# A change to a kernel

A Trainium2 kernel in raw Bass. Each change is traced through the code before it is run; then its result is given, and at the end why.

## The inputs

From the reference program:

~~~python
kernel_name = 'mk_cond_resid_d4_seqx_r2_8e0f27'
~~~

The reference program's inputs, by name, type and shape:

~~~text
x: float32 [4, 1024, 512]
cond_1024: float32 [4, 512]
L0_cond_Wx: float32 [512, 512]
L0_cond_Wh: float32 [512, 512]
L0_cond_b: float32 [512]
L1_cond_conv_b: float32 [512]
L1_cond_Wp: float32 [512, 128]
L1_cond_bp: float32 [128]
L1_cond_Ws: float32 [512, 64]
L1_cond_bs: float32 [64]
L1_cond_A_log: float32 [64]
L1_cond_dt_log: float32 [64]
L1_cond_Wo: float32 [64, 512]
L1_cond_bo: float32 [512]
L2_cond_Wx: float32 [512, 2048]
L2_cond_Wh: float32 [512, 2048]
L2_cond_b: float32 [2048]
L3_cond_base_layer: float32 [512, 512]
L3_cond_w1: float32 [512, 512]
L3_cond_b1: float32 [512]
L3_cond_w2: float32 [512, 8192]
L3_cond_b2: float32 [8192]
L3_cond_ln_g: float32 [512]
L3_cond_ln_b: float32 [512]
~~~

## The kernel

This version passes the check below. Parts that the changes do not touch are left out, as marked.

~~~python
import numpy as np
import concourse.bass as bass
from concourse import mybir
from contextlib import ExitStack
F32 = mybir.dt.float32
F16 = mybir.dt.float16
U32 = mybir.dt.uint32
ALU = mybir.AluOpType
ACT = mybir.ActivationFunctionType
AX = mybir.AxisListType
RMAX = bass.bass_isa.ReduceOp.max
P = 128
NB, T, D = 4, 1024, 512
CT = 32
NCH = T // CT
TOK = NB * CT
KB = D // P
QC = 32
NQ = P // QC
G = 4
GB = G * KB
NS = 64
TAPS = 4
RANK = 8
LN_EPS = 1e-5
H_SCALE = 4096.0
R_SCALE = 8192.0
NH = 2
HB = KB // NH
HG = G * HB
HW = HG * QC
LO = 16
XS = 2 * LO
PIECES = [(0, 12), (12, 24), (24, 30), (30, 32)]
W2C = 1024
W2R = 2 * D * RANK // W2C
DP = W2C // NQ // RANK
XT_STEP = 0
OUT_STEPS = [1, 2, 3, 11]
SSM_STEP = 4
L0_STEP = 7
SCAN_STEP = 11
WO_STEP = 12
L2_STEP = 14
L2_MM = 4
L2_ALL = GB * KB
def l2_last_step(g):
    return L2_STEP + (KB * KB * (g + 1) - 1) // L2_MM
def chunk_work(i):
    return dict(rnn=0 <= i < NCH, l0=i + 1 < NCH, l0_after=i + 2 < NCH, mid=1 <= i <= NCH, lstm=2 <= i <= NCH + 1, out=3 <= i <= NCH + 2)
FIRST_FULL, LAST_FULL = 3, NCH - 4
assert (LAST_FULL + 1 - FIRST_FULL) % 2 == 0
HEAD = list(range(0, FIRST_FULL))
TAIL = list(range(LAST_FULL + 1, NCH + 3))
def resid_stack_kernel(nc, x, cond, l0_Wx, l0_Wh, l0_b, conv_b, Wp, bp, Ws, bs, A_log, dt_log, Wo, bo,
                       l2_Wx, l2_Wh, l2_b, base, w1, b1, w2, b2, ln_g, ln_b, out):
    ctx = ExitStack()
    with ctx:
        def sb(name, shape, dt=F32):
            return ctx.enter_context(nc.sbuf_tensor(name, shape, dt))
        def pb(name):
            return ctx.enter_context(nc.psum_tensor(name, [P, 512], F32))
        def sem(name):
            return ctx.enter_context(nc.semaphore(name))
        stage = sb("stage", [P, 5 * 2048])
        def reuse(at):
            return stage[:, at * KB * TOK:(at + 1) * KB * TOK]
# ... lines 68 to 97 left out
        def hidden(v):
            return v.rearrange("p (b t n) -> p b t n", b=KB, t=CT)
        HALO = TAPS - 1
        xrow = sb("x_rows", [P, D])
        xT = [sb("xT_0", [P, KB, CT, NB])[:, :, :, :], hidden(reuse(0))]
        xr = [sb("rnn_in_0", [P, KB, CT, NB])[:, :, :, :], hidden(reuse(1))]
        hr = sb("rnn_h", [P, KB, CT, NB])
        x1T = [sb(f"x1T_{e}", [P, KB, HALO + CT, NB]) for e in range(2)]
        x2 = sb("x2", [P, KB, CT, NB])
        x2s = [sb("x2_scaled_0", [P, KB, CT, NB])[:, :, :, :], hidden(reuse(2))]
        xl = [sb(f"lstm_in_{e}", [P, CT, GB, NB]) for e in range(2)]
        hl = sb("lstm_h_scaled", [P, KB, CT, NB])
        x3s = [sb("x3_scaled_0", [P, KB, CT, NB])[:, :, :, :], hidden(reuse(8))]
# ... lines 111 to 113 left out
        r_s1 = sb("rnn_sum1", [P, KB, NB])
        r_s2 = sb("rnn_sum2", [P, KB, NB])
# ... lines 116 to 157 left out
        arrive = sem("engines_arrived")
        x_arrived = sem("x_arrived")
        go = {e: sem(f"go_{e}") for e in ("pe", "act", "vec", "pool")}
        names = [f"{n}{h}" for h in range(NH) for n in ("lstm_mm", "lstm_summed", "lstm_gated", "lstm_cell", "lstm_tanhc",
                                                        "lstm_h_ready", "lstm_in_ready")]
        names += ["rnn_mm", "rnn_summed", "rnn_tanh", "rnn_h_ready", "vec_done", "pool_done", "act_done",
                  "tap_ready", "xT_mm", "xT_ready", "l0_mm", "l0_ready", "conv_ready", "ssm_mm", "ssm_out", "exp_ready", "recip_ready",
                  "den_ready", "drive_ready", "scan_ready", "y_ready", "wo_mm", "wo_out", "x2_scaled",
                  "x2_ready", "l2_mm", "l2_ready", "out_mm", "out_ready", "out_stored"]
        S = {n: sem(n) for n in names}
        nums = sorted(s.num for s in S.values())
        assert nums == list(range(nums[0], nums[0] + len(nums)))
        chunk_sems = range(nums[0], nums[-1] + 1)
        block = ctx.enter_context(nc.Block())
        def rows(w):
            return w.rearrange("(k p) n -> p k n", p=P)
        def column(v):
            return v.rearrange("(k p) -> p k", p=P)
        def pipeline(eng, body):
            for i in HEAD:
                body(i, i % 2, i, chunk_work(i))
            with eng.Fori(FIRST_FULL, LAST_FULL + 1, 2) as i:
                for h in range(2):
                    body(i + h, (FIRST_FULL + h) % 2, None, chunk_work(FIRST_FULL + h))
            for i in TAIL:
                body(i, i % 2, i, chunk_work(i))
        def meet(eng, name):
            eng.drain().then_inc(arrive, 1)
            eng.wait_ge(go[name], 1)
            eng.sem_clear(go[name])
        @block.sync
        def _(sp):
# ... lines 190 to 228 left out
                                f = P * a + DP * q
                                sp.dma_start(dst[:, n, f:f + DP], xw[QC * q + n:QC * q + n + 1, half * (W2R // 2) + a, :, :]
                                             ).then_inc(d_xab, 16)
            def body(i, _par, _known, w):
                if w["l0_after"]:
                    sp.wait_ge(S["xT_mm"], 1)
                    sp.dma_start(xrow[:, :], x_v[i + 2]).then_inc(x_arrived, 16)
                if w["out"]:
                    sp.wait_ge(S["out_ready"], 1)
                    for n in range(NB):
                        sp.dma_start(out_v[i - 3, n], orow[CT * n:CT * (n + 1), :]).then_inc(S["out_stored"], 16)
                    sp.wait_ge(S["out_stored"], 16 * NB)
                if w["l0_after"]:
                    sp.wait_ge(x_arrived, 16)
                    sp.sem_clear(x_arrived)
                sp.wait_ge(arrive, 4)
                sp.sem_clear(chunk_sems)
                sp.sem_clear(arrive)
                for e in go.values():
                    sp.sem_inc(e, 1)
            sp.wait_ge(q_pe, PE_X0)
            sp.dma_start(xrow[:, :], x_v[1]).then_inc(x_arrived, 16)
            sp.wait_ge(x_arrived, 16)
            sp.sem_clear(x_arrived)
            sp.wait_ge(arrive, 4)
            sp.sem_clear(arrive)
            for e in go.values():
# ... lines 256 to 258 left out
        def _(pool):
            nc.gpsimd.memset(ident[:, :], 0.0).then_inc(q_id, 1)
            pool.wait_ge(q_id, 1)
            nc.gpsimd.affine_select(out=ident[:, :], in_=ident[:, :], compare_op=ALU.not_equal, fill=1.0, base=0,
                                    pattern=[[-1, P]], channel_multiplier=1).then_inc(q_id, 1)
            pool.wait_ge(q_vec, 1)
            nc.gpsimd.partition_all_reduce(wmaxa[:, 0:1], wmax[:, 0:1], P, RMAX).then_inc(q_pool, 1)
            pool.wait_ge(q_vec, V_LMAX)
            nc.gpsimd.partition_all_reduce(wmaxa[:, 1:2], wmax[:, 1:2], P, RMAX).then_inc(q_pool, 1)
            meet(pool, "pool")
            def body(_i, par, known, w):
                n = [0]
                def step(ins):
                    n[0] += 1
                    ins.then_inc(S["pool_done"], 1)
                    pool.wait_ge(S["pool_done"], n[0])
                Q = nc.gpsimd
                def fill(s):
                    for h in range(NH):
                        if s >= 2:
                            pool.wait_ge(S[f"lstm_summed{h}"], s - 1)
                        Q.tensor_copy(tr[h][s % 2][:, :, XS:XS + NB],
                                      xl[par][:, s, h * HG:(h + 1) * HG, :]).then_inc(S[f"lstm_in_ready{h}"], 1)
                def convolve(b):
                    pool.wait_ge(S["tap_ready"], TAPS * (b + 1))
                    for k in range(1, TAPS):
                        ins = Q.tensor_tensor(conv[:, b, :, :], conv[:, b, :, :], taps[k - 1][:, b, :, :], ALU.add)
                        if k < TAPS - 1:
                            step(ins)
                    ins.then_inc(S["conv_ready"], 1)
                def series(c, last=False):
                    step(Q.tensor_scalar(pol_b, pol_a, c, None, ALU.add))
                    step(Q.tensor_tensor(pol_a, pol_b, sr if last else qr, ALU.mult))
                def residuals(a, z):
                    ts = slice(a, z)
                    if w["rnn"]:
                        pool.wait_ge(S["rnn_tanh"], z)
                        step(Q.tensor_tensor(x1T[par][:, :, HALO + a:HALO + z, :], xT[par][:, :, ts, :], hr[:, :, ts, :], ALU.add))
                    if w["lstm"]:
                        for h in range(NH):
                            pool.wait_ge(S[f"lstm_h_ready{h}"], z)
                        step(Q.tensor_tensor(x3s[par][:, :, ts, :], x2s[par][:, :, ts, :], hl[:, :, ts, :], ALU.add))
                if known == 2:
                    step(Q.tensor_tensor(xl[par][:, 0, :, :], xl[par][:, 0, :, :],
                                         h0l[:, :, :, :, :].rearrange("p h g b n -> p (h g b) n"), ALU.add))
# ... lines 304 to 306 left out
                for s in range(CT):
                    if w["lstm"] and s + 2 < CT:
                        fill(s + 2)
                    if w["mid"]:
                        if 1 <= s <= KB:
                            convolve(s - 1)
                        if s == SSM_STEP + 3:
                            pool.wait_ge(S["exp_ready"], 1)
                            Q.tensor_scalar(den[:, :], ez[:, :], 2.0, None, ALU.add).then_inc(S["den_ready"], 1)
                            step(Q.tensor_scalar(drive[:, :], uu[:, :], spt[:, 1:2], None, ALU.mult))
                            pool.wait_ge(S["recip_ready"], 1)
                            step(Q.tensor_tensor(sr[:, :], ez[:, :], rden[:, :], ALU.mult))
                            step(Q.tensor_tensor(qr[:, :], sr[:, :], sr[:, :], ALU.mult))
# ... lines 320 to 323 left out
                        if s == SSM_STEP + 5:
# ... lines 325 to 328 left out
                            step(Q.tensor_tensor(bt[:, :], pol_b, zmax[:, :], ALU.add))
                            Q.tensor_tensor(drive[:, :], drive[:, :], bt[:, :], ALU.mult).then_inc(S["drive_ready"], 1)
                        if s == SCAN_STEP + 1:
                            pool.wait_ge(S["scan_ready"], 1)
                            Q.tensor_tensor(y[:, :], states[:, :, :].rearrange("p t n -> p (t n)"), ct[:, :], ALU.mult
                                            ).then_inc(S["y_ready"], 1)
                        if s == WO_STEP + 1:
                            pool.wait_ge(S["wo_out"], KB)
                            Q.tensor_tensor(x2[:, :, :, :], x2[:, :, :, :], x1T[1 - par][:, :, HALO:HALO + CT, :], ALU.add
                                            ).then_inc(S["x2_ready"], 1)
                    if w["rnn"] and w["mid"] and s == WO_STEP:
                        step(Q.tensor_copy(x1T[par][:, :, 0:HALO, :], x1T[1 - par][:, :, CT:CT + HALO, :]))
                    for a, z in PIECES:
                        if s == z:
                            residuals(a, z)
                if w["rnn"] or w["lstm"]:
                    residuals(*PIECES[-1])
                meet(pool, "pool")
            pipeline(pool, body)
        @block.scalar
        def _(act):
            act.wait_ge(q_pe, PE_X0)
            nc.scalar.activation(xT[0].rearrange("p b t n -> p b n t"),
                                 psX[:, :].rearrange("p (b n t) -> p b n t", b=KB, n=NB), ACT.Identity).then_inc(q_act, 1)
            act.wait_ge(q_pe, PE_X0 + KB)
            for m in range(KB):
                nc.scalar.activation(xr[0][:, m, :, :], psI[:, TOK * m:TOK * (m + 1)].rearrange("p (t n) -> p t n", n=NB),
                                     ACT.Identity, bias=b_rnn[:, m:m + 1]).then_inc(q_act, 1)
            act.wait_ge(d_small, 16 * 13)
            nc.scalar.activation(spw[:, 0, :], ab[:, :], ACT.Abs).then_inc(q_act, 1)
            act.wait_ge(q_act, A_XR0 + 1)
            nc.scalar.activation(spw[:, 1, :], spw[:, 0, :], ACT.Exp, scale=-1.0).then_inc(q_act, 1)
            act.wait_ge(q_vec, V_LNVAR)
            nc.scalar.activation(stat[:, 3:4], stat[:, 2:3], ACT.Sqrt).then_inc(q_act, 1)
            act.wait_ge(d_ln, 16 * (2 + NB * (2 + NQ)))
            act.wait_ge(q_pe, PE_W1 + KB)
            for m in range(KB):
                nc.scalar.activation(hmT[:, m, :], psB[:, NB * m:NB * (m + 1)], ACT.Gelu, bias=b1T[:, m:m + 1]).then_inc(q_act, 1)
            meet(act, "act")
            A = nc.scalar
            def body(_i, par, _known, w):
                def gates(h, s):
                    act.wait_ge(S[f"lstm_summed{h}"], s + 1)
                    A.activation(gate[h][:, :, :].rearrange("p g q -> p (g q)"), arg[h][:, :, :].rearrange("p g n -> p (g n)"),
                                 ACT.Tanh, scale=unscale[:, 1:2]).then_inc(S[f"lstm_gated{h}"], 1)
                def tanh_cell(h, s):
                    act.wait_ge(S[f"lstm_cell{h}"], s + 1)
                    A.activation(tc[h][:, :], cell[h][:, :], ACT.Tanh, scale=0.5).then_inc(S[f"lstm_tanhc{h}"], 1)
                for s in range(CT):
                    if w["lstm"]:
                        gates(0, s)
                        tanh_cell(0, s)
                        gates(1, s)
                        tanh_cell(1, s)
                    if w["rnn"]:
                        act.wait_ge(S["rnn_summed"], s + 1)
                        A.activation(hr[:, :, s, :], r_s2[:, :, :], ACT.Tanh).then_inc(S["rnn_tanh"], 1)
                    if w["l0"]:
                        if s == XT_STEP + 1:
                            act.wait_ge(S["xT_mm"], 1)
                            A.activation(xT[1 - par].rearrange("p b t n -> p b n t"),
                                         psX[:, :].rearrange("p (b n t) -> p b n t", b=KB, n=NB),
                                         ACT.Identity).then_inc(S["xT_ready"], 1)
                        if s == L0_STEP + KB:
                            act.wait_ge(S["l0_mm"], 1)
                            for m in range(KB):
                                A.activation(xr[1 - par][:, m, :, :],
                                             psI[:, TOK * m:TOK * (m + 1)].rearrange("p (t n) -> p t n", n=NB),
                                             ACT.Identity, bias=b_rnn[:, m:m + 1]).then_inc(S["l0_ready"], 1)
                    if w["mid"]:
                        if s < KB:
# ... lines 400 to 402 left out
                                             bias=b_conv[:, s:s + 1] if k == 0 else 0.0).then_inc(S["tap_ready"], 1)
                        if s == WO_STEP + 1:
                            act.wait_ge(S["x2_ready"], 1)
                            A.activation(x2s[1 - par], x2[:, :, :, :], ACT.Copy, scale=2 * H_SCALE).then_inc(S["x2_scaled"], 1)
                        if s == SSM_STEP + 3:
                            act.wait_ge(S["ssm_mm"], 1)
                            A.activation(zabs[:, :], psS[0:NS, 0:TOK], ACT.Abs, bias=b_B[:, :]).then_inc(S["act_done"], 1)
                            A.activation(uu[:, :], psS[0:NS, 2 * TOK:3 * TOK], ACT.Identity, bias=b_u[:, :]).then_inc(S["ssm_out"], 1)
                            act.wait_ge(S["act_done"], 1)
                            A.activation(ez[:, :], zabs[:, :], ACT.Exp, scale=-1.0).then_inc(S["exp_ready"], 1)
                            A.activation(zmax[:, :], psS[0:NS, 0:TOK], ACT.Relu, bias=b_B[:, :]).then_inc(S["ssm_out"], 1)
                            A.activation(ct[:, :], psS[0:NS, TOK:2 * TOK], ACT.Tanh, bias=b_C[:, :]).then_inc(S["ssm_out"], 1)
                        if s == WO_STEP:
                            act.wait_ge(S["wo_mm"], 1)
                            for b in range(KB):
                                A.activation(x2[:, b, :, :], psX[:, TOK * b:TOK * (b + 1)].rearrange("p (t n) -> p t n", n=NB),
                                             ACT.Identity, bias=b_out[:, b:b + 1]).then_inc(S["wo_out"], 1)
                        for g in range(G):
                            if s == l2_last_step(g) + 1:
                                act.wait_ge(S["l2_mm"], g + 1)
                                ps = (psA, psB)[g % 2]
                                for b in range(KB):
                                    h, hb = b // HB, b % HB
                                    A.activation(
                                        xl[1 - par][:, :, h * HG + g * HB + hb, :],
                                        ps[:, TOK * b:TOK * (b + 1)].rearrange("p (t n) -> p t n", n=NB), ACT.Identity,
                                        bias=b_lsc[:, h, g, hb:hb + 1],
                                        scale=xscale[:, g // (G - 1):g // (G - 1) + 1]).then_inc(S["l2_ready"], 1)
                    if w["out"] and s == OUT_STEPS[-1] + 1:
                        act.wait_ge(S["out_mm"], 1)
                        A.activation(orow[:, :], psOut[:, :], ACT.Copy, scale=0.5 / H_SCALE).then_inc(S["out_ready"], 1)
                meet(act, "act")
            pipeline(act, body)
        @block.vector
        def _(vec):
            n = [0]
            def prep(ins, wait=True):
                n[0] += 1
                ins.then_inc(q_vec, 1)
                if wait:
                    vec.wait_ge(q_vec, n[0])
            V = nc.vector
# ... lines 445 to 447 left out
            def scales(e, hs):
                prep(V.tensor_scalar(wpow[:, e:e + 1], wmaxa[:, e:e + 1], 1e-18, None, ALU.max))
                prep(V.tensor_scalar(wpow[:, e:e + 1].bitcast(U32), wpow[:, e:e + 1].bitcast(U32), 0x7F800000, None, ALU.bitwise_and))
                prep(V.tensor_scalar(wscale[:, e:e + 1].bitcast(U32), wpow[:, e:e + 1].bitcast(U32), 0x7F800000, None, ALU.bitwise_xor))
                prep(V.tensor_scalar(wscale[:, e:e + 1], wscale[:, e:e + 1], 4096.0, None, ALU.mult))
                prep(V.tensor_scalar(unscale[:, e:e + 1], wpow[:, e:e + 1], 0.5 / 4096.0 / hs, None, ALU.mult))
# ... lines 454 to 537 left out
                assert n[0] == V_LAYER + u + 1, n[0]
            prep(V.tensor_tensor(xr[0][:, :, 0, :], xr[0][:, :, 0, :], h0r[:, :, :], ALU.add))
            meet(vec, "vec")
            def body(_i, par, _known, w):
                n = [0]
                def mark(ins):
                    n[0] += 1
                    ins.then_inc(S["vec_done"], 1)
                    return n[0]
                def half(t, h):
                    return t[:, h * HB:(h + 1) * HB]
                def transpose(h, s):
                    vec.wait_ge(S[f"lstm_mm{h}"], s + 1)
                    return mark(V.transpose(tr[h][s % 2][:, :, 0:QC], psL[h][:, 0:HW].rearrange("p (g c) -> p g c", c=QC)))
                def reduce(h, s, at):
                    vec.wait_ge(S[f"lstm_in_ready{h}"], s + 1)
                    vec.wait_ge(S["vec_done"], at)
                    three = tr[h][s % 2][:, :, :].rearrange("p g (s n) -> p g s n", n=NB)[:, :, 0:XS // NB + 1:LO // NB, :]
                    V.tensor_reduce(arg[h][:, :, :], three.rearrange("p g s n -> p g n s"), AX.X, ALU.add
                                    ).then_inc(S[f"lstm_summed{h}"], 1)
                def parts(h, s):
                    vec.wait_ge(S[f"lstm_gated{h}"], s + 1)
                    mark(V.scalar_tensor_tensor(out=c_f[h][:, :], in0=gate[h][:, 1, :], scalar=1.0, in1=cell[h][:, :],
                                                op0=ALU.add, op1=ALU.mult))
                    return mark(V.scalar_tensor_tensor(out=c_i[h][:, :], in0=gate[h][:, 0, :], scalar=1.0, in1=gate[h][:, 3, :],
                                                       op0=ALU.add, op1=ALU.mult))
                def new_cell(h, at):
                    vec.wait_ge(S["vec_done"], at)
                    V.scalar_tensor_tensor(out=cell[h][:, :], in0=c_f[h][:, :], scalar=0.5, in1=c_i[h][:, :],
                                           op0=ALU.mult, op1=ALU.add).then_inc(S[f"lstm_cell{h}"], 1)
                def out_gate(h):
                    return mark(V.tensor_scalar(o_s[h][:, :], gate[h][:, 2, :], 1.0, H_SCALE, ALU.add, ALU.mult))
                def new_h(h, s, o_at):
                    vec.wait_ge(S[f"lstm_tanhc{h}"], s + 1)
                    vec.wait_ge(S["vec_done"], o_at)
                    o3 = o_s[h][:, :].rearrange("p (b n) -> p b n", b=HB)
                    t3 = tc[h][:, :].rearrange("p (b n) -> p b n", b=HB)
                    mark(V.tensor_tensor(half(hl, h)[:, :, s, :], o3, t3, ALU.mult))
                    return mark(V.tensor_tensor(half(hls, h)[:, :, 0:NB], o3, t3, ALU.mult))
                def lo_part(h, s, at):
                    vec.wait_ge(S["vec_done"], at)
                    V.tensor_tensor(half(hls, h)[:, :, LO:LO + NB], half(hl, h)[:, :, s, :], half(hls, h)[:, :, 0:NB], ALU.subtract
                                    ).then_inc(S[f"lstm_h_ready{h}"], 1)
                def rnn_sum1(s):
                    vec.wait_ge(S["rnn_mm"], s + 1)
                    return mark(V.scalar_tensor_tensor(out=r_s1[:, :, :], in0=ps_rnn[:, :, 0, :], scalar=unscale[:, 0:1],
                                                       in1=xr[par][:, :, s, :], op0=ALU.mult, op1=ALU.add))
                def rnn_sum2(at):
                    vec.wait_ge(S["vec_done"], at)
                    V.scalar_tensor_tensor(out=r_s2[:, :, :], in0=ps_rnn[:, :, 1, :], scalar=unscale[:, 0:1],
                                           in1=r_s1[:, :, :], op0=ALU.mult, op1=ALU.add).then_inc(S["rnn_summed"], 1)
                for s in range(CT):
                    if w["lstm"]:
                        at = transpose(0, s)
                        reduce(0, s, at)
                        t_at = transpose(1, s)
# ... lines 594 to 599 left out
                        at = parts(1, s)
                        new_cell(1, at)
                        o_at = out_gate(1)
                    if w["rnn"]:
                        r_at = rnn_sum1(s)
                    if w["lstm"]:
                        at = new_h(1, s, o_at)
                    if w["rnn"]:
                        rnn_sum2(r_at)
                    if w["lstm"]:
                        lo_part(1, s, at)
                    if w["rnn"]:
                        vec.wait_ge(S["rnn_tanh"], s + 1)
                        at = mark(V.tensor_scalar(hrs[:, :, 0, :], hr[:, :, s, :], R_SCALE, None, ALU.mult))
                        vec.wait_ge(S["vec_done"], at)
                        V.scalar_tensor_tensor(out=hrs[:, :, 1, :], in0=hr[:, :, s, :], scalar=R_SCALE, in1=hrs[:, :, 0, :],
                                               op0=ALU.mult, op1=ALU.subtract).then_inc(S["rnn_h_ready"], 1)
                    if w["mid"]:
                        if s == SSM_STEP + 3:
                            vec.wait_ge(S["den_ready"], 1)
                            V.reciprocal(rden[:, :], den[:, :]).then_inc(S["recip_ready"], 1)
                        if s == SCAN_STEP:
                            vec.wait_ge(S["drive_ready"], 1)
                            dv = drive[:, :].rearrange("p (t n) -> p t n", n=NB)
                            for b in range(NB):
                                at = mark(V.tensor_tensor_scan(states[:, :, b], decay[:, :], dv[:, :, b], st0[:, b:b + 1], ALU.mult, ALU.add))
                            vec.wait_ge(S["vec_done"], at)
                            V.tensor_copy(st0[:, :], states[:, CT - 1, :]).then_inc(S["scan_ready"], 1)
                meet(vec, "vec")
            pipeline(vec, body)
        @block.tensor
        def _(pe):
            mm = nc.tensor.matmul
            pe.wait_ge(d_rnnw, 16 * (3 + NB))
            for m in range(KB):
                for k in range(KB):
# ... lines 636 to 666 left out
            for q in range(W2R):
# ... lines 668 to 675 left out
                last.then_inc(q_pe, 1)
            pe.wait_ge(d_xab, 16 * 2 * NQ * NB * (W2R // 2))
            pe.wait_ge(q_vec, V_XW)
            for u in range(NB * KB):
                if u >= 2:
                    pe.wait_ge(q_vec, V_LAYER + u - 1)
                w_ = xab[:, u // KB, P * (u % KB):P * (u % KB + 1)]
                mm((psA, psB)[u % 2][:, :], w_, xbb[:, u // KB, :], start=True, stop=True).then_inc(q_pe, 1)
            meet(pe, "pe")
            def body(_i, par, _known, w):
                for s in range(CT):
                    if w["lstm"]:
                        def products(h, k, parts=(0, 1)):
                            for e in parts:
                                for j in range(NQ):
                                    ins = mm(psL[h][QC * j:QC * j + LO + NB, 0:HW], hls[:, k, :], whl[:, k, h, e, j, :],
                                             start=(k == 0 and e == 0), stop=(k == KB - 1 and e == 1), tile_position=(0, QC * j))
                            return ins
                        if s > 0:
                            pe.wait_ge(S["lstm_h_ready0"], s)
                        products(0, 0)
                        products(0, 1)
                        products(1, 0, (0,))
                        if s > 0:
                            pe.wait_ge(S["lstm_h_ready1"], s)
                        products(0, 2)
                        products(0, 3).then_inc(S["lstm_mm0"], 1)
                        products(1, 0, (1,))
                        products(1, 1)
                        products(1, 2)
                        products(1, 3).then_inc(S["lstm_mm1"], 1)
                    if w["rnn"]:
                        if s > 0:
                            pe.wait_ge(S["rnn_h_ready"], s)
                        for m in range(KB):
                            for k in range(KB):
# ... lines 712 to 715 left out
                        last.then_inc(S["rnn_mm"], 1)
                    if w["out"] and s in OUT_STEPS:
                        k = OUT_STEPS.index(s)
                        for n in range(NB):
                            last = mm(psOut[CT * n:CT * (n + 1), :], x3s[1 - par][:, k, :, n], layer[:, n, k, :],
                                      start=(k == 0), stop=(k == KB - 1), tile_position=(0, CT * n))
                        if k == KB - 1:
                            last.then_inc(S["out_mm"], 1)
                    if w["l0"] and s == XT_STEP:
                        for b in range(KB):
                            last = x_transpose(mm, xrow, psX, ident, b)
                        last.then_inc(S["xT_mm"], 1)
                    if w["mid"] and SSM_STEP <= s < SSM_STEP + 3:
                        c = s - SSM_STEP
                        if c == 0:
                            pe.wait_ge(S["conv_ready"], KB)
                        for k in range(KB):
                            w_ = wp[:, k, NS * c:NS * (c + 1)] if c < 2 else ws[:, k, :]
                            r_ = conv[:, k, :, :] if c < 2 else x1T[1 - par][:, k, HALO:HALO + CT, :]
                            last = mm(psS[0:NS, TOK * c:TOK * (c + 1)], w_, r_.rearrange("p t n -> p (t n)"),
                                      start=(k == 0), stop=(k == KB - 1))
                        if c == 2:
                            last.then_inc(S["ssm_mm"], 1)
                    if w["l0"] and L0_STEP <= s < L0_STEP + KB:
                        if s == L0_STEP:
                            pe.wait_ge(S["xT_ready"], 1)
                        for k in range(KB):
                            last = rnn_in(mm, wxr, xT[1 - par], psI, s - L0_STEP, k)
                        if s == L0_STEP + KB - 1:
                            last.then_inc(S["l0_mm"], 1)
                    if w["mid"] and s == WO_STEP:
                        pe.wait_ge(S["y_ready"], 1)
                        for b in range(KB):
                            w_ = wo[:, P * b:P * (b + 1)]
                            last = mm(psX[:, TOK * b:TOK * (b + 1)], w_, y[:, :], start=True, stop=True)
                        last.then_inc(S["wo_mm"], 1)
                    if w["mid"] and s >= L2_STEP:
                        for u in range(L2_MM * (s - L2_STEP), min(L2_MM * (s - L2_STEP + 1), L2_ALL)):
                            g, b, k = u // (KB * KB), u // KB % KB, u % KB
                            if u == 0:
                                pe.wait_ge(S["x2_ready"], 1)
                                if w["l0"]:
                                    pe.wait_ge(S["l0_ready"], KB)
                            if g >= 2 and b == 0 and k == 0:
                                pe.wait_ge(S["l2_ready"], KB * (g - 1))
                            w_ = wxl[:, k, g * D + P * b:g * D + P * (b + 1)]
                            last = mm((psA, psB)[g % 2][:, TOK * b:TOK * (b + 1)], w_, x2[:, k, :, :].rearrange("p t n -> p (t n)"),
                                      start=(k == 0), stop=(k == KB - 1))
                            if b == KB - 1 and k == KB - 1:
                                last.then_inc(S["l2_mm"], 1)
                meet(pe, "pe")
            pipeline(pe, body)
def x_transpose(mm, xrow, psX, ident, b):
    w_ = xrow[:, P * b:P * (b + 1)]
    return mm(psX[:, TOK * b:TOK * (b + 1)], w_, ident[:, :], start=True, stop=True)
def rnn_in(mm, wxr, xT, psI, m, k):
    w_ = wxr[:, k, P * m:P * (m + 1)]
    return mm(psI[:, TOK * m:TOK * (m + 1)], w_, xT[:, k, :, :].rearrange("p t n -> p (t n)"),
              start=(k == 0), stop=(k == KB - 1))
# ... lines 775 to 788 left out
V_RSPLIT = 1 + 5 + 2 * KB * KB
V_LMAX = V_RSPLIT + 8 + 1
V_SPLIT = V_LMAX + 7 + 5 * KB * G
V_DECAY = V_SPLIT + 1 + G + G + 1 + 13 + 4
V_LNVAR = V_DECAY + 6
V_AE = V_LNVAR + 4
V_AET = V_AE + 1
V_XW = V_AET + W2R * NQ
V_LAYER = V_XW + KB
PE_X0 = 1
PE_H0 = PE_X0 + KB + 1
PE_AET = PE_H0 + 1
PE_W1 = PE_AET
PE_W2 = PE_W1 + KB
PE_LAYER = PE_W2 + W2R
# ... lines 804 to 806 left out
A_SQRT = A_EXP0 + 1
A_GELU = A_SQRT + KB
_INS = ['x', 'cond_1024', 'L0_cond_Wx', 'L0_cond_Wh', 'L0_cond_b', 'L1_cond_conv_b', 'L1_cond_Wp', 'L1_cond_bp',
# ... lines 810 to 812 left out
def kernel(**inputs):
# ... lines 814 to 817 left out
    for name in _INS:
        a = np.ascontiguousarray(inputs[name])
        arrays[f"in_{name}"] = a
        args.append(nc.dram_tensor(f"in_{name}", a.shape, mybir.dt.from_np(a.dtype), kind="ExternalInput").ap())
    out = nc.dram_tensor("out_0", (NB, T, D), F32, kind="ExternalOutput").ap()
# ... lines 823 to 826 left out
~~~

## The check

Each version is built for the chip and then run in the instruction-level simulator with its race detector on. The run must end, and the outputs must be finite and agree with the reference within bounds. A version can fail by a data race, a semaphore race, a deadlock, NaN or inf, wrong values, a read of memory that it has not written, or a refusal by the build. The simulator fills memory that was never written with NaN and refuses most reads of bytes that still belong to an earlier tile.

## Change 1, to the kernel above

~~~diff
--- before.py
+++ after.py
@@ -39,16 +39,18 @@
 OUT_STEPS = [1, 2, 3, 11]
 SSM_STEP = 4
 L0_STEP = 7
-SCAN_STEP = 11
+SCAN_STEP = 10
 WO_STEP = 12
+ARRIVE_STEP = 20
 L2_STEP = 14
 L2_MM = 4
 L2_ALL = GB * KB
 def l2_last_step(g):
     return L2_STEP + (KB * KB * (g + 1) - 1) // L2_MM
 def chunk_work(i):
-    return dict(rnn=0 <= i < NCH, l0=i + 1 < NCH, l0_after=i + 2 < NCH, mid=1 <= i <= NCH, lstm=2 <= i <= NCH + 1, out=3 <= i <= NCH + 2)
-FIRST_FULL, LAST_FULL = 3, NCH - 4
+    return dict(rnn=0 <= i < NCH, l0=i >= 0 and i + 1 < NCH, l0_after=i >= 0 and i + 2 < NCH, mid=1 <= i <= NCH,
+                lstm=2 <= i <= NCH + 1, out=3 <= i <= NCH + 2)
+FIRST_FULL, LAST_FULL = 4, NCH - 3
 assert (LAST_FULL + 1 - FIRST_FULL) % 2 == 0
 HEAD = list(range(0, FIRST_FULL))
 TAIL = list(range(LAST_FULL + 1, NCH + 3))
@@ -162,12 +164,14 @@
                                                         "lstm_h_ready", "lstm_in_ready")]
         names += ["rnn_mm", "rnn_summed", "rnn_tanh", "rnn_h_ready", "vec_done", "pool_done", "act_done",
                   "tap_ready", "xT_mm", "xT_ready", "l0_mm", "l0_ready", "conv_ready", "ssm_mm", "ssm_out", "exp_ready", "recip_ready",
-                  "den_ready", "drive_ready", "scan_ready", "y_ready", "wo_mm", "wo_out", "x2_scaled",
-                  "x2_ready", "l2_mm", "l2_ready", "out_mm", "out_ready", "out_stored"]
-        S = {n: sem(n) for n in names}
-        nums = sorted(s.num for s in S.values())
-        assert nums == list(range(nums[0], nums[0] + len(nums)))
-        chunk_sems = range(nums[0], nums[-1] + 1)
+                  "den_ready", "drive_ready", "scan_ready", "y_ready", "wo_mm", "wo_out",
+                  "x2_ready", "l2_mm", "l2_ready", "out_mm", "out_ready", "out_stored", "x1_ready", "x3_ready", "next_x_arrived"]
+        sets = [{n: sem(f"{n}_{e}") for n in names} for e in range(2)]
+        set_range = []
+        for e in range(2):
+            nums = sorted(s.num for s in sets[e].values())
+            assert nums == list(range(nums[0], nums[0] + len(nums)))
+            set_range.append(range(nums[0], nums[-1] + 1))
         block = ctx.enter_context(nc.Block())
         def rows(w):
             return w.rearrange("(k p) n -> p k n", p=P)
@@ -175,14 +179,17 @@
             return v.rearrange("(k p) -> p k", p=P)
         def pipeline(eng, body):
             for i in HEAD:
-                body(i, i % 2, i, chunk_work(i))
-            with eng.Fori(FIRST_FULL, LAST_FULL + 1, 2) as i:
+                body(i, i % 2, i, chunk_work(i), chunk_work(i - 1))
+            with eng.Fori(FIRST_FULL, LAST_FULL, 2) as i:
                 for h in range(2):
-                    body(i + h, (FIRST_FULL + h) % 2, None, chunk_work(FIRST_FULL + h))
+                    body(i + h, (FIRST_FULL + h) % 2, None, chunk_work(FIRST_FULL + h), chunk_work(FIRST_FULL + 1))
             for i in TAIL:
-                body(i, i % 2, i, chunk_work(i))
+                body(i, i % 2, i, chunk_work(i), chunk_work(i - 1))
         def meet(eng, name):
             eng.drain().then_inc(arrive, 1)
+            eng.wait_ge(go[name], 1)
+            eng.sem_clear(go[name])
+        def next_chunk(eng, name):
             eng.wait_ge(go[name], 1)
             eng.sem_clear(go[name])
         @block.sync
@@ -229,27 +236,24 @@
                                 f = P * a + DP * q
                                 sp.dma_start(dst[:, n, f:f + DP], xw[QC * q + n:QC * q + n + 1, half * (W2R // 2) + a, :, :]
                                              ).then_inc(d_xab, 16)
-            def body(i, _par, _known, w):
+            def body(i, par, _known, w, _p):
+                S = sets[par]
                 if w["l0_after"]:
                     sp.wait_ge(S["xT_mm"], 1)
-                    sp.dma_start(xrow[:, :], x_v[i + 2]).then_inc(x_arrived, 16)
+                    sp.dma_start(xrow[:, :], x_v[i + 2]).then_inc(S["next_x_arrived"], 16)
                 if w["out"]:
                     sp.wait_ge(S["out_ready"], 1)
                     for n in range(NB):
                         sp.dma_start(out_v[i - 3, n], orow[CT * n:CT * (n + 1), :]).then_inc(S["out_stored"], 16)
                     sp.wait_ge(S["out_stored"], 16 * NB)
-                if w["l0_after"]:
-                    sp.wait_ge(x_arrived, 16)
-                    sp.sem_clear(x_arrived)
                 sp.wait_ge(arrive, 4)
-                sp.sem_clear(chunk_sems)
+                sp.sem_clear(set_range[1 - par])
                 sp.sem_clear(arrive)
                 for e in go.values():
                     sp.sem_inc(e, 1)
             sp.wait_ge(q_pe, PE_X0)
             sp.dma_start(xrow[:, :], x_v[1]).then_inc(x_arrived, 16)
             sp.wait_ge(x_arrived, 16)
-            sp.sem_clear(x_arrived)
             sp.wait_ge(arrive, 4)
             sp.sem_clear(arrive)
             for e in go.values():
@@ -266,7 +270,8 @@
             pool.wait_ge(q_vec, V_LMAX)
             nc.gpsimd.partition_all_reduce(wmaxa[:, 1:2], wmax[:, 1:2], P, RMAX).then_inc(q_pool, 1)
             meet(pool, "pool")
-            def body(_i, par, known, w):
+            def body(_i, par, known, w, p):
+                S, S_last = sets[par], sets[1 - par]
                 n = [0]
                 def step(ins):
                     n[0] += 1
@@ -277,6 +282,8 @@
                     for h in range(NH):
                         if s >= 2:
                             pool.wait_ge(S[f"lstm_summed{h}"], s - 1)
+                        elif p["lstm"]:
+                            pool.wait_ge(S_last[f"lstm_summed{h}"], CT - 1 + s)
                         Q.tensor_copy(tr[h][s % 2][:, :, XS:XS + NB],
                                       xl[par][:, s, h * HG:(h + 1) * HG, :]).then_inc(S[f"lstm_in_ready{h}"], 1)
                 def convolve(b):
@@ -293,11 +300,15 @@
                     ts = slice(a, z)
                     if w["rnn"]:
                         pool.wait_ge(S["rnn_tanh"], z)
-                        step(Q.tensor_tensor(x1T[par][:, :, HALO + a:HALO + z, :], xT[par][:, :, ts, :], hr[:, :, ts, :], ALU.add))
+                        Q.tensor_tensor(x1T[par][:, :, HALO + a:HALO + z, :], xT[par][:, :, ts, :], hr[:, :, ts, :], ALU.add
+                                        ).then_inc(S["x1_ready"], 1)
                     if w["lstm"]:
                         for h in range(NH):
                             pool.wait_ge(S[f"lstm_h_ready{h}"], z)
-                        step(Q.tensor_tensor(x3s[par][:, :, ts, :], x2s[par][:, :, ts, :], hl[:, :, ts, :], ALU.add))
+                        Q.tensor_tensor(x3s[par][:, :, ts, :], x2s[par][:, :, ts, :], hl[:, :, ts, :], ALU.add
+                                        ).then_inc(S["x3_ready"], 1)
+                if w["lstm"]:
+                    pool.wait_ge(S_last["l2_ready"], GB)
                 if known == 2:
                     step(Q.tensor_tensor(xl[par][:, 0, :, :], xl[par][:, 0, :, :],
                                          h0l[:, :, :, :, :].rearrange("p h g b n -> p (h g b) n"), ALU.add))
@@ -307,6 +318,8 @@
                 for s in range(CT):
                     if w["lstm"] and s + 2 < CT:
                         fill(s + 2)
+                    if s == ARRIVE_STEP:
+                        pool.sem_inc(arrive, 1)
                     if w["mid"]:
                         if 1 <= s <= KB:
                             convolve(s - 1)
@@ -337,13 +350,14 @@
                             Q.tensor_tensor(x2[:, :, :, :], x2[:, :, :, :], x1T[1 - par][:, :, HALO:HALO + CT, :], ALU.add
                                             ).then_inc(S["x2_ready"], 1)
                     if w["rnn"] and w["mid"] and s == WO_STEP:
+                        pool.wait_ge(S_last["x1_ready"], len(PIECES))
                         step(Q.tensor_copy(x1T[par][:, :, 0:HALO, :], x1T[1 - par][:, :, CT:CT + HALO, :]))
                     for a, z in PIECES:
                         if s == z:
                             residuals(a, z)
                 if w["rnn"] or w["lstm"]:
                     residuals(*PIECES[-1])
-                meet(pool, "pool")
+                next_chunk(pool, "pool")
             pipeline(pool, body)
         @block.scalar
         def _(act):
@@ -366,7 +380,8 @@
                 nc.scalar.activation(hmT[:, m, :], psB[:, NB * m:NB * (m + 1)], ACT.Gelu, bias=b1T[:, m:m + 1]).then_inc(q_act, 1)
             meet(act, "act")
             A = nc.scalar
-            def body(_i, par, _known, w):
+            def body(_i, par, _known, w, p):
+                S, S_last = sets[par], sets[1 - par]
                 def gates(h, s):
                     act.wait_ge(S[f"lstm_summed{h}"], s + 1)
                     A.activation(gate[h][:, :, :].rearrange("p g q -> p (g q)"), arg[h][:, :, :].rearrange("p g n -> p (g n)"),
@@ -380,9 +395,13 @@
                         tanh_cell(0, s)
                         gates(1, s)
                         tanh_cell(1, s)
+                    if s == 0 and p["rnn"]:
+                        act.wait_ge(S_last["x1_ready"], len(PIECES))
                     if w["rnn"]:
                         act.wait_ge(S["rnn_summed"], s + 1)
                         A.activation(hr[:, :, s, :], r_s2[:, :, :], ACT.Tanh).then_inc(S["rnn_tanh"], 1)
+                    if s == ARRIVE_STEP:
+                        act.sem_inc(arrive, 1)
                     if w["l0"]:
                         if s == XT_STEP + 1:
                             act.wait_ge(S["xT_mm"], 1)
@@ -403,7 +422,7 @@
                                              bias=b_conv[:, s:s + 1] if k == 0 else 0.0).then_inc(S["tap_ready"], 1)
                         if s == WO_STEP + 1:
                             act.wait_ge(S["x2_ready"], 1)
-                            A.activation(x2s[1 - par], x2[:, :, :, :], ACT.Copy, scale=2 * H_SCALE).then_inc(S["x2_scaled"], 1)
+                            A.activation(x2s[1 - par], x2[:, :, :, :], ACT.Copy, scale=2 * H_SCALE)
                         if s == SSM_STEP + 3:
                             act.wait_ge(S["ssm_mm"], 1)
                             A.activation(zabs[:, :], psS[0:NS, 0:TOK], ACT.Abs, bias=b_B[:, :]).then_inc(S["act_done"], 1)
@@ -430,8 +449,10 @@
                                         scale=xscale[:, g // (G - 1):g // (G - 1) + 1]).then_inc(S["l2_ready"], 1)
                     if w["out"] and s == OUT_STEPS[-1] + 1:
                         act.wait_ge(S["out_mm"], 1)
+                        if p["out"]:
+                            act.wait_ge(S_last["out_stored"], 16 * NB)
                         A.activation(orow[:, :], psOut[:, :], ACT.Copy, scale=0.5 / H_SCALE).then_inc(S["out_ready"], 1)
-                meet(act, "act")
+                next_chunk(act, "act")
             pipeline(act, body)
         @block.vector
         def _(vec):
@@ -538,7 +559,8 @@
                 assert n[0] == V_LAYER + u + 1, n[0]
             prep(V.tensor_tensor(xr[0][:, :, 0, :], xr[0][:, :, 0, :], h0r[:, :, :], ALU.add))
             meet(vec, "vec")
-            def body(_i, par, _known, w):
+            def body(_i, par, _known, w, p):
+                S, S_last = sets[par], sets[1 - par]
                 n = [0]
                 def mark(ins):
                     n[0] += 1
@@ -579,6 +601,8 @@
                     V.tensor_tensor(half(hls, h)[:, :, LO:LO + NB], half(hl, h)[:, :, s, :], half(hls, h)[:, :, 0:NB], ALU.subtract
                                     ).then_inc(S[f"lstm_h_ready{h}"], 1)
                 def rnn_sum1(s):
+                    if s == 0 and p["l0"]:
+                        vec.wait_ge(S_last["l0_ready"], KB)
                     vec.wait_ge(S["rnn_mm"], s + 1)
                     return mark(V.scalar_tensor_tensor(out=r_s1[:, :, :], in0=ps_rnn[:, :, 0, :], scalar=unscale[:, 0:1],
                                                        in1=xr[par][:, :, s, :], op0=ALU.mult, op1=ALU.add))
@@ -587,6 +611,8 @@
                     V.scalar_tensor_tensor(out=r_s2[:, :, :], in0=ps_rnn[:, :, 1, :], scalar=unscale[:, 0:1],
                                            in1=r_s1[:, :, :], op0=ALU.mult, op1=ALU.add).then_inc(S["rnn_summed"], 1)
                 for s in range(CT):
+                    if s == ARRIVE_STEP:
+                        vec.sem_inc(arrive, 1)
                     if w["lstm"]:
                         at = transpose(0, s)
                         reduce(0, s, at)
@@ -600,15 +626,10 @@
                         at = parts(1, s)
                         new_cell(1, at)
                         o_at = out_gate(1)
-                    if w["rnn"]:
-                        r_at = rnn_sum1(s)
-                    if w["lstm"]:
                         at = new_h(1, s, o_at)
-                    if w["rnn"]:
-                        rnn_sum2(r_at)
-                    if w["lstm"]:
                         lo_part(1, s, at)
                     if w["rnn"]:
+                        rnn_sum2(rnn_sum1(s))
                         vec.wait_ge(S["rnn_tanh"], s + 1)
                         at = mark(V.tensor_scalar(hrs[:, :, 0, :], hr[:, :, s, :], R_SCALE, None, ALU.mult))
                         vec.wait_ge(S["vec_done"], at)
@@ -625,7 +646,7 @@
                                 at = mark(V.tensor_tensor_scan(states[:, :, b], decay[:, :], dv[:, :, b], st0[:, b:b + 1], ALU.mult, ALU.add))
                             vec.wait_ge(S["vec_done"], at)
                             V.tensor_copy(st0[:, :], states[:, CT - 1, :]).then_inc(S["scan_ready"], 1)
-                meet(vec, "vec")
+                next_chunk(vec, "vec")
             pipeline(vec, body)
         @block.tensor
         def _(pe):
@@ -682,8 +703,11 @@
                 w_ = xab[:, u // KB, P * (u % KB):P * (u % KB + 1)]
                 mm((psA, psB)[u % 2][:, :], w_, xbb[:, u // KB, :], start=True, stop=True).then_inc(q_pe, 1)
             meet(pe, "pe")
-            def body(_i, par, _known, w):
+            def body(_i, par, _known, w, p):
+                S, S_last = sets[par], sets[1 - par]
                 for s in range(CT):
+                    if s == ARRIVE_STEP:
+                        pe.sem_inc(arrive, 1)
                     if w["lstm"]:
                         def products(h, k, parts=(0, 1)):
                             for e in parts:
@@ -691,21 +715,26 @@
                                     ins = mm(psL[h][QC * j:QC * j + LO + NB, 0:HW], hls[:, k, :], whl[:, k, h, e, j, :],
                                              start=(k == 0 and e == 0), stop=(k == KB - 1 and e == 1), tile_position=(0, QC * j))
                             return ins
-                        if s > 0:
+                        if s == 0 and p["lstm"]:
+                            pe.wait_ge(S_last["lstm_h_ready0"], CT)
+                        elif s > 0:
                             pe.wait_ge(S["lstm_h_ready0"], s)
                         products(0, 0)
                         products(0, 1)
-                        products(1, 0, (0,))
-                        if s > 0:
+                        products(1, 0)
+                        if s == 0 and p["lstm"]:
+                            pe.wait_ge(S_last["lstm_h_ready1"], CT)
+                        elif s > 0:
                             pe.wait_ge(S["lstm_h_ready1"], s)
                         products(0, 2)
                         products(0, 3).then_inc(S["lstm_mm0"], 1)
-                        products(1, 0, (1,))
                         products(1, 1)
                         products(1, 2)
                         products(1, 3).then_inc(S["lstm_mm1"], 1)
                     if w["rnn"]:
-                        if s > 0:
+                        if s == 0 and p["rnn"]:
+                            pe.wait_ge(S_last["rnn_h_ready"], CT)
+                        elif s > 0:
                             pe.wait_ge(S["rnn_h_ready"], s)
                         for m in range(KB):
                             for k in range(KB):
@@ -716,17 +745,25 @@
                         last.then_inc(S["rnn_mm"], 1)
                     if w["out"] and s in OUT_STEPS:
                         k = OUT_STEPS.index(s)
+                        if k == 0:
+                            pe.wait_ge(S_last["x3_ready"], len(PIECES))
+                            if p["out"]:
+                                pe.wait_ge(S_last["out_ready"], 1)
                         for n in range(NB):
                             last = mm(psOut[CT * n:CT * (n + 1), :], x3s[1 - par][:, k, :, n], layer[:, n, k, :],
                                       start=(k == 0), stop=(k == KB - 1), tile_position=(0, CT * n))
                         if k == KB - 1:
                             last.then_inc(S["out_mm"], 1)
                     if w["l0"] and s == XT_STEP:
+                        if p["l0_after"]:
+                            pe.wait_ge(S_last["next_x_arrived"], 16)
                         for b in range(KB):
                             last = x_transpose(mm, xrow, psX, ident, b)
                         last.then_inc(S["xT_mm"], 1)
                     if w["mid"] and SSM_STEP <= s < SSM_STEP + 3:
-                        c = s - SSM_STEP
+                        c = (2, 0, 1)[s - SSM_STEP]
+                        if c == 2:
+                            pe.wait_ge(S_last["x1_ready"], len(PIECES))
                         if c == 0:
                             pe.wait_ge(S["conv_ready"], KB)
                         for k in range(KB):
@@ -734,11 +771,13 @@
                             r_ = conv[:, k, :, :] if c < 2 else x1T[1 - par][:, k, HALO:HALO + CT, :]
                             last = mm(psS[0:NS, TOK * c:TOK * (c + 1)], w_, r_.rearrange("p t n -> p (t n)"),
                                       start=(k == 0), stop=(k == KB - 1))
-                        if c == 2:
+                        if c == 1:
                             last.then_inc(S["ssm_mm"], 1)
                     if w["l0"] and L0_STEP <= s < L0_STEP + KB:
                         if s == L0_STEP:
                             pe.wait_ge(S["xT_ready"], 1)
+                            if p["mid"]:
+                                pe.wait_ge(S_last["l2_ready"], GB)
                         for k in range(KB):
                             last = rnn_in(mm, wxr, xT[1 - par], psI, s - L0_STEP, k)
                         if s == L0_STEP + KB - 1:
@@ -754,6 +793,8 @@
                             g, b, k = u // (KB * KB), u // KB % KB, u % KB
                             if u == 0:
                                 pe.wait_ge(S["x2_ready"], 1)
+                                if p["mid"]:
+                                    pe.wait_ge(S_last["l2_ready"], GB)
                                 if w["l0"]:
                                     pe.wait_ge(S["l0_ready"], KB)
                             if g >= 2 and b == 0 and k == 0:
@@ -763,7 +804,7 @@
                                       start=(k == 0), stop=(k == KB - 1))
                             if b == KB - 1 and k == KB - 1:
                                 last.then_inc(S["l2_mm"], 1)
-                meet(pe, "pe")
+                next_chunk(pe, "pe")
             pipeline(pe, body)
 def x_transpose(mm, xrow, psX, ident, b):
     w_ = xrow[:, P * b:P * (b + 1)]
~~~

### Trace

1. Diff hunks, in order.
- Constants: `SCAN_STEP` 11→10, `ARRIVE_STEP = 20`, `l0`/`l0_after` gain `i >= 0`, `FIRST_FULL, LAST_FULL` become 4 and 29.
- Semaphores: one set becomes `sets[0]`, `sets[1]`. `x2_scaled` goes; `x1_ready`, `x3_ready`, `next_x_arrived` come.
- `pipeline`: passes the previous chunk's work `p`; the Fori end becomes `LAST_FULL`.
- `next_chunk`: only waits and clears `go`, with no drain.
- sync: clears `set_range[1 - par]` after `arrive` reaches 4; the x DMA signals `next_x_arrived`.
- pool: `S_last` waits on `lstm_summed`, `l2_ready`, `x1_ready`; residual adds lose `step`.
- act: waits for `x1_ready` and `out_stored` of the last set; the x2s copy has no increment.
- vec: waits for the last `l0_ready`; new_h/lo_part now precede the rnn sums.
- PE: boundary waits on `S_last`; `products(1, 0)` whole; SSM order (2, 0, 1).

2. Loop cover. The old Fori(3, 29, 2) had to visit 3..27 for TAIL to begin at 29, so the end is exclusive. Fori(4, 29, 2) visits 4, 6, ..., 28: bodies 4..29, and TAIL is 30..34. The assert has 26 % 2 = 0. Largest load index: 29 + 2 = 31, inside 32 chunks. The odd span 25 against step 2 relies on an `i < end` test; no printed line contradicts that. Chunk 4 gets p = chunk_work(5), equal to chunk_work(3): all true. Parities match at 4 and 30.

3. Arrive and go. Four engines each add 1 at s = 20 of chunk i. sync waits for 4, clears the other set and `arrive`, then raises every `go`. An engine cannot add for i+1 before its `go`, so no fifth increment mixes in. Setup's `meet` uses the same counts once. Closed.

4. Is a set cleared while someone still waits on it? At chunk i the clear hits chunk i-1's set. Its `S_last` waits lie at: pool before the loop and s = 12; act s = 0 and 12; vec s = 0; PE s = 0, 1, 4, 7, 14. All precede 20. Chunk i+1 reuses the set only after `go`. Closed.

5. Can an increment land after the clear? `out_stored` is awaited in full (64) by sync itself. `next_x_arrived` of i-1 is awaited by PE at s = 0. `x1_ready` 4, `x3_ready` 4 and `l2_ready` 16 are awaited, four residual calls matching `len(PIECES)`. `l0_ready` 4 is awaited by vec. The exception is `rnn_h_ready` 32 of chunk 31: chunk 32 has no rnn, so PE never awaits it. vec, a FIFO queue, then runs twenty lstm steps with its own `vec_done` waits before adding to `arrive`, so that increment precedes the clear. `lstm_h_ready` 32 of chunk 33 is awaited by pool's last residual.

6. First and last trips. Chunk 0: chunk_work(-1) is all false, so no `S_last` wait; x_v[1] was awaited through `x_arrived` before `go`. Chunk 2: lstm first; pool waits `l2_ready` 16 from chunk 1, whose mid gives 4 × 4. p["lstm"] is false, so fills 0 and 1 have no older reader. Chunk 33: mid of 32 provides 16. Chunk 34: `x3_ready` from chunk 33 gives 4. No wait lacks its source.

7. Is hl overwritten while pool still reads it? vec writes hl at s = 0 of i after `lstm_in_ready` ≥ 1, raised by fill(0), which pool issues after every residual of i-1. The Trainium skill's GPSIMD page says each core serves its own partitions in turn and completion needs all eight cores, so fill(0) complete means the earlier adds are complete. Its warning concerns reading partitions of another core; these are elementwise on the same ones. Steps 30 and 31 are also covered by PE's `x3_ready` wait at s = 1.

8. x2s without a semaphore. act writes x2s at s = 13; pool reads it next chunk after `l2_ready` 16, whose increments belong to act instructions at s = 18..30. The Trainium skill states ScalarE's queue is strict FIFO. The reverse hazard: act at s = 13 follows `x2_ready`, behind PE's `x3_ready` wait. Closed.

9. hr, xT, x1T. act waits `x1_ready` 4 before the first tanh, so hr and xT[1-par] are free and x1T[1-par] is full for taps. PE waits it before c = 2. Pool waits it before the halo copy; in chunk 32 there is no halo copy, and pool's x2 add follows `wo_out`, behind act's `x1_ready` wait. x1T[par] is rewritten from s = 12, after the previous chunk's taps, SSM matmul and x2 add completed through `l2_ready`.

10. PSUM. psX: x_transpose at s = 0 follows PE's own wait for `x2_ready`, behind `wo_out` 4. psI: rewritten at s = 7 after `l2_ready` 16 of the last chunk; chunk 0's psI reads precede chunk 1's through vec's `l0_ready` wait, then `rnn_h_ready` at s = 1. This also holds should psI share psA or psB, whose declarations are left out. psA/psB: `l2_ready` 16 at u = 0. psOut: `out_ready` of the last set. psS: c = 2 goes first, but act's reads at the previous s = 7 precede its `wo_out`. `ssm_mm` now sits on c = 1, the last issued; TensorE matmuls complete in order. The three groups run one after another, so their start flags clear no open group.

11. `products(1, 0)` earlier: it reads hls block 0, covered by `lstm_h_ready0`; psL[1] was read by `transpose(1, s-1)`, before lo_part(0, s-1) on vec. vec rewrites hls half 0 only after waiting `lstm_mm1`.

12. Remaining buffers. xrow: DMA after `xT_mm`, read after 16. orow: `out_stored` 64. xr: vec's `l0_ready` wait. xl[1-par]: written at s ≥ 18, after pool's fills of i-1 were consumed. tr slots 0 and 1: `lstm_summed` 31 and 32 match steps 30 and 31. st0: `scan_ready` to pool to the next `drive_ready` to vec.

13. Deadlock at SCAN_STEP 10? vec s = 10 awaits `drive_ready`, from pool s = 9 (partly left out). Pool there has needed fill(11), which waits `lstm_summed` 10, raised at vec s = 9. vec's step 10 needs fill(10), done at pool s = 8. Pool's y at s = 11 follows, and PE's `y_ready` wait is at 12. SSM: `conv_ready` 4 comes at pool s = 4 and PE awaits it at s = 5. No cycle.

14. Capacity: 46 names twice is 92 semaphores, plus about twenty others, of the 256 on the core, of which some are reserved. The contiguity assert is as plausible as before.

15. Weighing: no fault is established. The riskiest new access is hl at s = 0 against pool's un-awaited residual adds, closed by `vec.wait_ge(S[f"lstm_in_ready{h}"], s + 1)` and pool order. Residual doubt lies with left-out lines, same-queue order as the detector sees it, and the odd Fori span. The forecast is a pass.

Verdict before the run: it passes the check (chance of passing: 78 in 100).

### Result

The version passed the check.

## Why change 1 passed

A near version deadlocked:

~~~text
DeadlockException: Deadlock detected!
simulate(): machine quiescent with 65 timeline(s) still parked — deadlock:
  core 0 I-22745: parked on SemWait { wait: SyncWait { sync_type: semaphore, id: 162, ant_name: Some("out_ready_0"), wait_mode: sem_ge_imm, wait_value: Some(1), wait_reg: None }, receive_overhead_ns: 29 }
  core 0 I-2937: parked on SemWait { wait: SyncWait { sync_type: semaphore, id: 168, ant_name: Some("lstm_summed0_1"), wait_mode: sem_ge_imm, wait_value: Some(3), wait_reg: None }, receive_overhead_ns: 8 }
~~~

From that version to this one:

~~~diff
--- before.py
+++ after.py
@@ -51,5 +51,5 @@
     return dict(rnn=0 <= i < NCH, l0=i >= 0 and i + 1 < NCH, l0_after=i >= 0 and i + 2 < NCH, mid=1 <= i <= NCH,
                 lstm=2 <= i <= NCH + 1, out=3 <= i <= NCH + 2)
-FIRST_FULL, LAST_FULL = 3, NCH - 4
+FIRST_FULL, LAST_FULL = 4, NCH - 3
 assert (LAST_FULL + 1 - FIRST_FULL) % 2 == 0
 HEAD = list(range(0, FIRST_FULL))
@@ -181,5 +181,5 @@
             for i in HEAD:
                 body(i, i % 2, i, chunk_work(i), chunk_work(i - 1))
-            with eng.Fori(FIRST_FULL, LAST_FULL + 1, 2) as i:
+            with eng.Fori(FIRST_FULL, LAST_FULL, 2) as i:
                 for h in range(2):
                     body(i + h, (FIRST_FULL + h) % 2, None, chunk_work(FIRST_FULL + h), chunk_work(FIRST_FULL + 1))
~~~

The place most easily broken is the first looped chunk. Inside the loop both bodies take one fixed predecessor record, `chunk_work(FIRST_FULL + 1)`, so it must describe what the chunk before the loop really did.

With `FIRST_FULL` 4, chunk 4 gets `chunk_work(5)`, and chunk 3 has the same work because `out=3 <= i <= NCH + 2` begins at 3. Chunk 3 itself runs in HEAD with `chunk_work(2)`, whose `out` is false, so its two `p["out"]` waits are not built.

In the near version `FIRST_FULL` is 3. Chunk 3 is then given `chunk_work(4)`, with `out` true, although chunk 2 stores nothing. At s = 1 PE runs `pe.wait_ge(S_last["out_ready"], 1)` with `S_last` being set 0, which chunk 2 never raises. That is the message's `out_ready_0`, value 1.

PE has already issued the LSTM products of s = 0 and 1, so `lstm_summed0` of set 1 stops at 2. The wait for 3 on `lstm_summed0_1` fits `gates(0, 2)` or `fill(4)`; the message does not say which engine.

The Fori end changes no trip count: 4 to 29 or 30 by 2 gives 13 trips. The deciding rule comes from the code: every wait needs a source in the named set.

On a chip. No chip run of this version is shown, and a pass in the simulator leaves that open.

The trace in hindsight. Step 2 decided it: "Chunk 4 gets p = chunk_work(5), equal to chunk_work(3): all true." It is the equality that the near version lacks at its own first looped chunk.

Step 14's 46 names per set recount correctly, and the ids agree: `out_ready_0` at 162 and `lstm_summed0_1` at 168 fit 46 consecutive semaphores per set.

The pass settles, for the simulator, the odd Fori span and the un-awaited residual adds of step 7. Step 7 (where `fill(0)` is called), step 11 (`new_h(0)`, `lo_part(0)`) and step 13 (part of the pool work at s = 9) leaned partly on left-out lines.

To carry over. When waits on a previous chunk's semaphores are built from a fixed predecessor record inside a loop, compare that record with the real chunk before the loop's first trip, flag by flag.
